# A change to a kernel

A Trainium2 kernel in raw Bass. Each change is traced through the code before it is run; then its result is given, and at the end why.

## The inputs

The reference program's inputs, by name, type and shape:

~~~text
x: float32 [1250, 768]
src: int32 [21250]
dst: int32 [21250]
edge_weight1: float32 [21250, 1]
L0_gnn_W_ah: float32 [768, 768]
L0_gnn_b_ah: float32 [768]
L0_gnn_W0: float32 [768, 768]
L0_gnn_a_src0: float32 [4, 192]
L0_gnn_a_dst0: float32 [4, 192]
L0_gnn_b0: float32 [768]
L0_gnn_W1: float32 [768, 768]
L0_gnn_a_src1: float32 [4, 192]
L0_gnn_a_dst1: float32 [4, 192]
L0_gnn_b1: float32 [768]
L0_gnn_W2: float32 [768, 768]
L0_gnn_a_src2: float32 [4, 192]
L0_gnn_a_dst2: float32 [4, 192]
L0_gnn_b2: float32 [768]
L0_gnn_W_out: float32 [2304, 768]
L0_gnn_b_out: float32 [768]
L0_mix_w_qkv: float32 [2304, 768]
L0_mix_w_proj: float32 [768, 768]
L0_mix_b_proj: float32 [768]
L0_mix_proj_mat: float32 [256, 64]
L0_ffn_switch_w: float32 [768, 8]
L0_ffn_switch_b: float32 [8]
L0_ffn_w1: float32 [8, 768, 384]
L0_ffn_b1: float32 [8, 384]
L0_ffn_w2: float32 [8, 384, 768]
L0_ffn_b2: float32 [8, 768]
~~~

## The kernel

This version passes the check below. Parts that the changes do not touch are left out, as marked.

~~~python
import itertools
from contextlib import ExitStack
import concourse.bass as bass
from concourse import mybir
ALU = mybir.AluOpType
ACT = mybir.ActivationFunctionType
AX = mybir.AxisListType
F32 = mybir.dt.float32
BF16 = mybir.dt.bfloat16
I32 = mybir.dt.int32
U32 = mybir.dt.uint32
U16 = mybir.dt.uint16
N, D, E = 1250, 768, 21250
P = 128
NT = -(-N // P)
# ... lines 16 to 29 left out
EXPERTS, F = 8, 384
# ... lines 31 to 33 left out
EP = 125
# ... lines 35 to 57 left out
PARTS = ((0, 105), (105, 195))
WIDEST = PARTS[0][1]
SLOT_TILES = 2 * EXPERTS
NOWHERE = 4096.0
COUNT_RATE, FIRST_EDGE_RATE, EDGE_RATE, ATTENTION_RATE = 0.6, 1.1, 0.6, 0.5
def rows(t):
    return min(P, N - t * P)
def at(t):
    return slice(t * P, t * P + rows(t))
# ... lines 67 to 275 left out
def row_block(block):
# ... lines 277 to 290 left out
    def one(name):
        return lambda i: [(name, 2 * NT * block + i)]
    yield from in_step([(7, store), (0, load), (4, whole(*(("row_turn",) if block else ("row_turn", "x_in2")))),
                        (6, whole(*(() if block else ("x_bias",)))), (6, one("row_mm")), (5, whole("row_split")),
                        (7, one("row_add"))], 2 * NT, ticks=2)
# ... lines 296 to 300 left out
def last_order():
    u0 = NT * LAYERS
    def one(name):
        return lambda t: [(name, t)]
    def loads(t):
        yield "row_in", u0 + t
        if t in (2, 5, 8):
            yield "w1_in", t // 3
            yield "w2_in", t // 3
            yield "b2_in", t // 3
    def new_x(t):
        yield "row_mm", 2 * (u0 + t) + 1
        yield "row_add", 2 * (u0 + t) + 1
        yield "new_x", t
        yield "new_norm", t
        yield "rows_out", t
    def choose(t):
        yield "logits", t
# ... lines 319 to 326 stand in the diff
    for j in range(4):
        yield "slots_in", j
        yield "own", next(own)
    for e in range(EXPERTS + 1):
        if e < EXPERTS:
            for j in range(2 * e, 2 * e + 2):
                yield "slots_turn", j
                if j + 4 < SLOT_TILES:
                    yield "slots_in", j + 4
                for t in itertools.islice(own, 3):
                    yield "own", t
            yield "hidden", e
            if e == 0:
                for i in range(3, WEIGHT_SETS):
                    yield "w1_in", i
                    yield "w2_in", i
# ... lines 343 to 346 left out
        if e:
            yield "expert_out", e - 1
            if e - 1 + WEIGHT_SETS < EXPERTS:
                yield "w2_in", e - 1 + WEIGHT_SETS
            if e - 1 + 3 < EXPERTS:
                yield "b2_in", e - 1 + 3
# ... lines 353 to 360 left out
        self.engine, self.signals, self.passed = engine, signals, {}
    def wait_ge(self, name, value):
        if self.passed.get(name, 0) < value:
            self.engine.wait_ge(self.signals[name], TAKEN_OVER[name][1] + value if name in TAKEN_OVER else value)
            self.passed[name] = value
SIGNALS = """
set_up pool_set keys edge_cols_in bias_col_in x_in0 x_in1 table_zero same_key placed scatter0 scatter1 ln_stat ln_root
xn_ready turned turned_hi turned_lo w_in0 w_in1 w_in2 w_hi w_lo a_in0 a_in1 wa_sum x1_mm x1_relu x1_hi x1_lo h_set
h_mm h_hi asd_in h_out0 h_out1 h_out2 as_turned as_row as_rows_out as_low_in feats_zero feats_in feats_hi feats_lo
v_set v_mm v_copy v_out0 v_out1 qk_mm qk_square qk_hi qk_lo norm_mm diag_in qk_out0 qk_out1 top_mm k_max top_v top_pe
# ... lines 371 to 377 stand in the diff
""".split()
TAKEN_OVER = {
    "shift_in0": ("x_in0", 80), "shift_in1": ("x_in1", 80),
    "bg_in0": ("a_in0", 64), "bg_in1": ("bias_col_in", 16), "v_in0": ("edge_cols_in", 32),
# ... lines 382 to 393 left out
def program(nc, x, src_rows, dst_rows, src_cols, dst_cols, W_ah, b_ah, Wg, a_src, a_dst, bg, W_out, b_out,
            wT_qkv, wT_proj, b_proj, projT, switch_w, switch_b, w1, b1_cols, w2, b2, out):
    ctx = ExitStack()
    with ctx:
        T, V, A, G = nc.tensor, nc.vector, nc.scalar, nc.gpsimd
        sem = {name: ctx.enter_context(nc.semaphore(name)) for name in SIGNALS}
        sem.update({name: sem[first] for name, (first, _) in TAKEN_OVER.items()})
        bank = [ctx.enter_context(nc.psum_tensor(f"bank{i}", [128, 512], F32)) for i in range(8)]
# ... lines 402 to 410 left out
        mixed_rows = dram("mixed_rows", (N, D))
# ... lines 412 to 414 left out
        base = 16512
        cursor = [base]
# ... lines 417 to 421 left out
        def put(name, shape, dt=F32):
            t = nc.alloc_sbuf_tensor_at(name, shape, dt, offset=cursor[0])
            cursor[0] += size(shape, dt)
            return t
# ... lines 426 to 428 left out
        r_spent = cursor[0]
# ... lines 430 to 434 left out
        over = cursor[0]
        count = put("count", [P, NT, N], U16)
        after_count = cursor[0]
        cursor[0] = over
        cols = [put(f"edge_cols{i}", [EP, CHUNKS], I32) for i in range(2)]
# ... lines 440 to 444 left out
        spare_i, spare = put("spare_i", [EP, 1], I32), put("spare", [EP, 1])
        assert cursor[0] <= after_count
        cursor[0] = over
        w1s, w2s = [put("w1_0", [128, KD, F])], [put("w2_0", [128, KF, D])]
        pm = put("pm", [P, 8, NT])
# ... lines 450 to 462 stand in the diff
        cursor[0] = at_logits
        iota_i = put("iota_i", [P, WIDEST], I32)
        r_a = cursor[0] = after_count
        xs = put("xs", [P, NT, D])
        r_b = cursor[0]
        cursor[0] = r_a
        x1T = [put(f"x1T_{p}", [128, KD, N], BF16) for p in ("hi", "lo")]
        assert cursor[0] <= r_b
        cursor[0] = r_a
        absent = put("absent", [P, NT, N], BF16)
        att1 = put("att1", [P, NT, 128])
        assert cursor[0] <= r_b
        cursor[0] = r_a
# ... lines 476 to 478 left out
        assert cursor[0] <= r_b
        cursor[0] = r_a
        sT_high = put("sT_high", [128, KD // 2, SLOTS])
        sr = [put(f"sr{i}", [P, D]) for i in range(3)]
        assert cursor[0] <= r_b
        cursor[0] = r_b
        wacc = put("wacc", [P, NT, D])
        x2 = wacc
        r_c = cursor[0]
        cursor[0] = r_b
        base_row = [put(f"base_row{i}", [P, D]) for i in range(4)]
        cursor[0] = r_b
        xnT = [put(f"xnT_{p}", [128, KD, N], BF16) for p in ("hi", "lo")]
        assert cursor[0] <= r_c
        cursor[0] = r_b
# ... lines 494 to 498 left out
        cursor[0] = r_b
# ... lines 500 to 503 left out
        cursor[0] = r_c
        wg = [[put(f"wg{i}_{p}", [128, KD, WIDE], BF16) for p in ("hi", "lo")] for i in range(2)]
        r_d = cursor[0]
        cursor[0] = r_c
# ... lines 508 to 512 left out
        cursor[0] = r_c
# ... lines 514 to 516 left out
        cursor[0] = r_c
# ... lines 518 to 522 left out
        cursor[0] = r_c
        xf = put("xf", [P, NT, D])
        mi = [put(f"mi{i}", [P, D]) for i in range(2)]
        assert cursor[0] <= r_d
        cursor[0] = r_c
# ... lines 528 to 530 left out
        cursor[0] = r_d
# ... lines 532 to 539 left out
        after = cursor[0]
        cursor[0] = r5
# ... lines 542 to 548 left out
        cursor[0] = r_d
        sT_low = put("sT_low", [128, KD // 2, SLOTS])
        after_features = cursor[0]
        cursor[0] = r_d
        w_o.insert(0, [put(f"w_o0_{p}", [128, KD, D], BF16) for p in ("hi", "lo")])
        assert cursor[0] <= after_features
        cursor[0] = r_d
        pr, ro = put("pr", [P, N]), put("ro", [P, N])
        mate, won = put("mate", [P, N], BF16), put("won", [P, N], BF16)
        even, win = put("even", [P, P], BF16), put("win", [P, P], BF16)
        cnt = put("cnt", [P, 3, NT])
# ... lines 560 to 568 stand in the diff
        qf = [put(f"qf{i}", [128, 2 * MT, P]) for i in range(4)]
        context = put("context", [128, MT, 2, HD + 1])
        q_max, q_shift = put("q_max", [P, NT, 2]), put("q_shift", [P, NT, 2])
        inv = put("inv", [P, 2, 2])
        assert cursor[0] <= after_features
        cursor[0] = after_features
        hb1 = put("hb1", [P, NT, HW])
        rb1 = [put(f"shift_b1{j}", [P, N]) for j in range(2)]
        assert cursor[0] <= r_e
        cursor[0] = r_e
        h_out = [put(f"h_row{i}", [P, GH, HW]) for i in range(3)]
        r_f = cursor[0]
        cursor[0] = r_e
        hb = [put("hb0", [P, NT, HW]), hb1]
        bgh = [put(f"bgh{i}", [P, GC]) for i in range(2)]
        assert cursor[0] <= r_f
        cursor[0] = after_features
        w1s.append(put("w1_1", [128, KD, F]))
        w2s.append(put("w2_1", [128, KF, D]))
# ... lines 588 to 590 left out
        assert cursor[0] <= r_f
        cursor[0] = r_f
        att = [put("att0", [P, NT, 128]), att1]
        cursor[0] = r_f
# ... lines 595 to 601 left out
        after = cursor[0]
        assert cursor[0] <= 229368
        cursor[0] = r_f
        as_row_sb = put("as_row", [8 * LAYERS, N])
        cursor[0] = r_f
        orow = [put(f"orow{i}", [128, D]) for i in range(2)]
        assert cursor[0] <= r_g
        cursor[0] = r_turned
        orow += [put(f"orow{i}", [128, D]) for i in (2, 3)]
        cursor[0] = r_g
        bo = put("bo", [P, D])
        cursor[0] = r_g
        w1s += [put("w1_2", [128, KD, F]), w1_3, w1_4]
        w2s += [put("w2_2", [128, KF, D]), w2_3, w2_4]
# ... lines 616 to 621 stand in the diff
        identP = ident[0:P, 0:P]
        half_bank = [b[:, :].bitcast(BF16) for b in bank]
        def ident_of(t):
            return ident[0:rows(t), 0:rows(t)]
        def by_tiles(d, t0, t1):
# ... lines 627 to 681 left out
        def tensor_program(engine):
# ... lines 683 to 791 left out
            def top_turn(_):
                pe.wait_ge("top_v", 1)
                T.transpose(bank[5][0:1, 0:P], top[0:P, 0:1], identP).then_inc(sem["top_pe"], 1)
# ... lines 795 to 863 left out
            def q_out(pair, b):
# ... lines 865 to 867 left out
                for u in range(2):
# ... lines 869 to 872 left out
                    for hh in range(2):
                        for m in range(MT):
                            ins = T.matmul(ov[0:R, u, hh, :], qf[q % 4][:, hh * MT + m, 0:R], context[:, m, hh, :],
                                           start=u == 0 and hh == 0 and m == 0, stop=m == MT - 1,
                                           skip_group_check=True)
# ... lines 878 to 904 left out
            def f_turn(t):
                R = rows(t)
                pe.wait_ge("acc_copied", 3 * 2 * LH)
                pe.wait_ge("xf_ready", t + 1)
                for g in range(2):
                    pe.wait_ge("f_hi", 2 * t + g - 1)
# ... lines 911 to 914 left out
            def logits(t):
                R = rows(t)
                pe.wait_ge("switch_in", 32)
                pe.wait_ge("f_hi", 2 * t + 2)
                pe.wait_ge("rank_rows", t)
                for k in range(KD):
                    ins = T.matmul(bank[2][0:R, 0:EXPERTS], fT[t % 2][:, k, 0:R], sw[:, k, :], start=k == 0,
                                   stop=k == KD - 1)
                ins.then_inc(sem["logit_mm"], 1)
            def rank_turn(t):
                R = rows(t)
                pe.wait_ge("route_v", ROUTE_STEPS * (t + 1))
                for a in range(2):
                    ins = T.transpose(bank[2][0:P, a * P:a * P + R], pm[0:R, 1 + a, t:t + 1].broadcast_to([R, P]),
                                      ident_of(t))
                ins.then_inc(sem["rank_turned"], 1)
            def beat_(t):
                R = rows(t)
                pe.wait_ge("ranks", 1 + RANK_STEPS * t + 2)
                pe.wait_ge("row_sum", 2 * NT * LAYERS)
                for u in range(t):
                    for a, beaten in enumerate((mate, won)):
                        ins = T.matmul(bank[7][0:P, u:u + 1], beaten[0:R, at(u)], signs[0:R, a:a + 1],
                                       start=t == 1 and a == 0, stop=t == NT - 1 and a == 1, skip_group_check=True)
# ... lines 939 to 951 stand in the diff
                for g in range(2):
                    pe.wait_ge("slots_lo" if g else "slots_hi", j)
                    for k in range(3):
                        kk = 3 * g + k
                        ins = T.transpose(bank[2 + g][:, k * n:(k + 1) * n],
                                          sr[j % 4][0:n, kk * 128:(kk + 1) * 128], ident[0:n, 0:n])
                    ins.then_inc(sem["slots_turned"], 1)
            def hidden(e):
# ... lines 960 to 962 left out
                for f in range(KF):
                    i = KF * e + f
                    pe.wait_ge("gelu", i - 1)
                    for k in range(KD):
                        ins = T.matmul(bank[i % 2][:, 0:CAP], w1s[e % WEIGHT_SETS][:, k, f * 128:(f + 1) * 128],
                                       sT_of(k)[:, e * CAP:(e + 1) * CAP], start=k == 0, stop=k == KD - 1)
                    ins.then_inc(sem["hid_mm"], 1)
            def expert_out(e):
                pe.wait_ge("gelu", KF * (e + 1))
                pe.wait_ge(f"w2_in{e % WEIGHT_SETS}", 16 * (e // WEIGHT_SETS + 1))
                for part, (r0, r1) in enumerate(PARTS):
# ... lines 974 to 980 left out
            mine = dict(keys_turn=keys_turn, turn=turn, x1=x1, h=h, as_rows=as_rows_, v=v, qk=qk, norms=norms, k_top=k_top, top_turn=top_turn, top_spread=top_spread,
                        count_turn=count_turn, gather=gather, dash=dash, k_sum=k_sum, q_turn=q_turn, q_out=q_out,
                        row_turn=row_turn, row_mm=row_mm, f_turn=f_turn, logits=logits,
                        rank_turn=rank_turn, beat=beat_, map=map_, slots_turn=slots_turn, hidden=hidden, expert_out=expert_out)
# ... lines 985 to 987 left out
        def vector_program(engine):
# ... lines 989 to 995 left out
            def keys(_):
                ve.wait_ge("edge_cols_in", 32)
                V.scalar_tensor_tensor(key_c[:, :], cols[0][:, :], float(N), cols[1][:, :], ALU.mult,
                                       ALU.add).then_inc(sem["keys"], 1)
                ve.wait_ge("pool_set", 5)
                V.tensor_copy(spare[:, :], spare_i[:, :]).then_inc(sem["keys"], 1)
            def ln_stats(b):
# ... lines 1003 to 1016 left out
                V.tensor_scalar(v, v, LN_EPS, None, ALU.add).then_inc(sem["ln_stat"], 1)
# ... lines 1018 to 1020 left out
                V.tensor_tensor(u, v, r, ALU.mult).then_inc(sem["ln_stat"], 1)
                ve.wait_ge("ln_stat", n + 3)
                V.tensor_tensor(u, u, r, ALU.mult).then_inc(sem["ln_stat"], 1)
                ve.wait_ge("ln_stat", n + 4)
                V.tensor_scalar(u, u, -0.5, 1.5, ALU.mult, ALU.add).then_inc(sem["ln_stat"], 1)
                ve.wait_ge("ln_stat", n + 5)
                V.tensor_tensor(r, r, u, ALU.mult).then_inc(sem["ln_stat"], 1)
            def norm(t):
# ... lines 1029 to 1031 left out
                V.tensor_scalar(xn[t % 2][0:R, :], xs[0:R, t, :], stats[0:R, t, 12:13], stats[0:R, t, 14:15],
                                ALU.subtract, ALU.mult).then_inc(sem["xn_ready"], 1)
            def turn(t):
                R = rows(t)
                for g in range(2):
# ... lines 1037 to 1040 left out
                    V.tensor_tensor(xnT[1][:, ks, at(t)], ps, xnT[0][:, ks, at(t)],
                                    ALU.subtract).then_inc(sem["turned_lo"], 1)
            def w_split(j):
                buf, parts = w_views(j)
                ve.wait_ge("w_hi", j + 1)
                V.tensor_tensor(parts[1], buf, parts[0], ALU.subtract).then_inc(sem["w_lo"], 1)
# ... lines 1047 to 1069 left out
            def x1(n):
# ... lines 1071 to 1073 left out
                V.tensor_tensor(x1T[1][:, m, c0:c1], x1f[n % 2][:, 0:c1 - c0], x1T[0][:, m, c0:c1],
                                ALU.subtract).then_inc(sem["x1_lo"], 1)
# ... lines 1076 to 1086 left out
            def as_rows_(_):
                for t in range(NT):
                    R = rows(t)
                    ve.wait_ge("as_turned", t + 1)
                    V.tensor_copy(as_row_sb[:, at(t)], bank[6 + t % 2][0:8 * LAYERS, 0:R]).then_inc(sem["as_row"], 1)
                ve.wait_ge("asd_in", NT * LAYERS)
                for l in range(LAYERS):
                    V.tensor_scalar(as_low[:, :, 4 * l:4 * l + 4], asd[:, :, 8 * l:8 * l + 4], SLOPE - 1.0, None,
                                    ALU.mult).then_inc(sem["as_low_in"], 1)
# ... lines 1096 to 1130 left out
            def norms(m):
                n = m // NC
                which, pair = 1 - n % 2, n // 2
# ... lines 1134 to 1151 left out
            def top_spread(_):
# ... lines 1153 to 1156 left out
                V.tensor_scalar(k_shift[:, :, :], diag[:, 1, :, :], top[0:P, 2:3], -1.0, ALU.add,
                                ALU.mult).then_inc(sem["top_v"], 1)
            def count_(t):
# ... lines 1160 to 1162 left out
                V.tensor_tensor(count[:, t, :], tb[0][:, :], tb[1][:, :], ALU.add).then_inc(sem["counted"], 1)
                ve.wait_ge("counted", 2 * t + 1)
                V.tensor_tensor(count[0:R, t, at(t)], count[0:R, t, at(t)], ident_of(t),
                                ALU.add).then_inc(sem["counted"], 1)
# ... lines 1167 to 1186 left out
            def shifts(l):
# ... lines 1188 to 1192 left out
                V.tensor_tensor(mz[:, :, :], m_col[:, ls, :].rearrange("p h t -> p t h"), ad,
                                ALU.add).then_inc(sem["shift_v"], 1)
# ... lines 1195 to 1199 left out
                V.tensor_tensor(shift[:, :, 0:GH], ad, ms[:, :, :], ALU.subtract).then_inc(sem["shift_v"], 1)
                V.scalar_tensor_tensor(shift[:, :, GH:2 * GH], ad, SLOPE, ms[:, :, :], ALU.mult,
                                       ALU.subtract).then_inc(sem["shift_v"], 1)
# ... lines 1203 to 1221 left out
            def weigh(i):
# ... lines 1223 to 1226 left out
                V.scalar_tensor_tensor(e, e, 1.0, count[:, 2 * pair:2 * pair + 2, ns], ALU.min,
                                       ALU.mult).then_inc(sem["edge_w"], 1)
# ... lines 1229 to 1240 left out
            def q_exp(pair, t):
# ... lines 1242 to 1252 left out
                V.scalar_tensor_tensor(q_shift[0:R, t, :], q_max[0:R, t, :], -1.0, diag[0:R, 0, t, 2 * pair:2 * pair + 2],
                                       ALU.mult, ALU.subtract).then_inc(sem["q_max"], 1)
# ... lines 1255 to 1263 left out
            def out_split(jj):
                ve.wait_ge("out_hi", jj + 1)
                V.tensor_tensor(w_o[jj // KD % 2][1][:, jj % KD, :], st2[jj % 2][:, :],
                                w_o[jj // KD % 2][0][:, jj % KD, :], ALU.subtract).then_inc(sem["out_lo"], 1)
            def x_bias(u):
# ... lines 1269 to 1271 left out
                V.tensor_tensor(xr[u % 2][0:R, :], xr[u % 2][0:R, :], bp[0:R, :], ALU.add).then_inc(sem["x_biased"], 1)
            def row_split(u):
                R = rows(u % NT)
                for g in range(2):
# ... lines 1276 to 1280 left out
                    if u < NT:
                        V.tensor_tensor(lo, ps, hi, ALU.subtract).then_inc(sem["row_lo"], 1)
                    else:
                        V.scalar_tensor_tensor(lo, ps, 0.0, hi, ALU.max, ALU.subtract).then_inc(sem["row_lo"], 1)
            def row_add(i):
# ... lines 1286 to 1291 left out
                if block == 0:
                    ve.wait_ge("x_biased", u + 1)
                    V.tensor_tensor(xr[u % 2][0:R, cs], b, xr[u % 2][0:R, cs], ALU.add).then_inc(sem["row_sum"], 1)
                elif block == 1:
# ... lines 1296 to 1298 left out
                    V.tensor_tensor(wacc[0:R, t, cs], b, bo[0:R, cs], ALU.add).then_inc(sem["row_sum"], 1)
                else:
                    ve.wait_ge("row_sum", i - 2 * NT + 1)
                    V.tensor_tensor(wacc[0:R, t, cs], b, wacc[0:R, t, cs], ALU.add).then_inc(sem["row_sum"], 1)
            def expert_setup(_):
                ve.wait_ge("iotas", 3)
# ... lines 1305 to 1319 stand in the diff
                V.bn_stats(st[:, 6:12], xt[:, D // 2:D]).then_inc(sem["x2"], 1)
                ve.wait_ge("x2", 3 * t + 2)
                V.bn_aggr(st[:, 12:14], st[:, 0:12]).then_inc(sem["x2"], 1)
            def new_norm(t):
# ... lines 1324 to 1326 left out
                ve.wait_ge("x2", 3 * (t + 1))
                V.tensor_scalar(v, v, LN_EPS, None, ALU.add).then_inc(sem["x2_norm"], 1)
                ve.wait_ge("x2_root", t + 1)
                V.reciprocal(r, u).then_inc(sem["x2_norm"], 1)
                ve.wait_ge("x2_norm", n + 2)
                V.tensor_tensor(u, v, r, ALU.mult).then_inc(sem["x2_norm"], 1)
                ve.wait_ge("x2_norm", n + 3)
                V.tensor_tensor(u, u, r, ALU.mult).then_inc(sem["x2_norm"], 1)
                ve.wait_ge("x2_norm", n + 4)
                V.tensor_scalar(u, u, -0.5, 1.5, ALU.mult, ALU.add).then_inc(sem["x2_norm"], 1)
                ve.wait_ge("x2_norm", n + 5)
                V.tensor_tensor(r, r, u, ALU.mult).then_inc(sem["x2_norm"], 1)
                ve.wait_ge("x2_norm", n + 6)
                V.tensor_scalar(xf[0:R, t, :], x2[0:R, t, :], stats3[0:R, t, 12:13], stats3[0:R, t, 14:15],
                                ALU.subtract, ALU.mult).then_inc(sem["xf_ready"], 1)
            def logits(t):
# ... lines 1343 to 1345 left out
                ve.wait_ge("iota_f", 3)
                V.tensor_tensor(lg[0:R, t, :], bank[2][0:R, 0:EXPERTS], sbias[0:R, :],
                                ALU.add).then_inc(sem["route_v"], 1)
            def route(t):
# ... lines 1350 to 1352 left out
                most, prob, which, total = (pm[0:R, i, t:t + 1] for i in (0, 1, 2, 7))
                ve.wait_ge("route_v", n + 1)
                V.tensor_reduce(most, lt, AX.X, ALU.max).then_inc(sem["route_v"], 1)
                ve.wait_ge("iota_f", 2)
                ve.wait_ge("route_v", n + 2)
                V.tensor_scalar(et, lt, most, None, ALU.subtract).then_inc(sem["route_v"], 1)
                V.scalar_tensor_tensor(lt, lt, most, iota8[0:R, :], ALU.is_lt, ALU.max).then_inc(sem["route_v"], 1)
                ve.wait_ge("route_v", n + 4)
                V.tensor_reduce(which, lt, AX.X, ALU.min).then_inc(sem["route_v"], 1)
                ve.wait_ge("route_exp", t + 1)
                V.tensor_reduce(total, et, AX.X, ALU.add).then_inc(sem["route_v"], 1)
                ve.wait_ge("route_v", n + 6)
                V.reciprocal(prob, total).then_inc(sem["route_v"], 1)
            def rank(t):
# ... lines 1367 to 1369 left out
                prob, which = pm[0:R, 1, t:t + 1], pm[0:R, 2, t:t + 1]
                if t == 0:
# ... lines 1372 to 1374 left out
                    V.memset(cnt[:, :, :], 0.0).then_inc(sem["ranks"], 1)
                ve.wait_ge("rank_rows", t + 1)
                ve.wait_ge("ranks", n)
                ve.wait_ge("beat", t - 1)
                V.tensor_scalar(mate[0:R, 0:hi], ro[0:R, 0:hi], which, None, ALU.is_equal).then_inc(sem["ranks"], 1)
                ve.wait_ge("ranks", n + 1)
                for p0, p1, op, j in ((0, lo, ALU.is_ge, 0), (lo, hi, ALU.is_gt, 1)):
                    if p1 > p0:
                        ins = V.scalar_tensor_tensor(won[0:R, p0:p1], pr[0:R, p0:p1], prob, mate[0:R, p0:p1], op,
                                                     ALU.mult, accum_out=cnt[0:R, j, t:t + 1])
                ins.then_inc(sem["ranks"], 1)
                V.scalar_tensor_tensor(even[0:R, 0:R], pr[0:R, lo:hi], prob, mate[0:R, lo:hi], ALU.is_equal,
                                       ALU.mult).then_inc(sem["ranks"], 1)
                ve.wait_ge("pool_set", 10)
                ve.wait_ge("ranks", n + 3)
                V.scalar_tensor_tensor(win[0:R, 0:R], even[0:R, 0:R], 1.0, earlier[0:R, 0:R], ALU.mult, ALU.mult,
                                       accum_out=cnt[0:R, 2, t:t + 1]).then_inc(sem["ranks"], 1)
            def ranked(_):
                ve.wait_ge("ranks", RANK_STEPS * NT + 1)
                V.tensor_reduce(pm[:, 3, :], cnt[:, :, :].rearrange("p a t -> p t a"), AX.X,
                                ALU.add).then_inc(sem["slotted"], 1)
                ve.wait_ge("beat", NT - 1)
                ve.wait_ge("slotted", 1)
                V.tensor_tensor(pm[:, 3, 0:NT - 1], pm[:, 3, 0:NT - 1], bank[7][:, 0:NT - 1],
                                ALU.add).then_inc(sem["slotted"], 1)
                ve.wait_ge("slotted", 2)
# ... lines 1401 to 1436 stand in the diff
                e, s0, n = slots_of(j)
                ve.wait_ge("slots_turned", 2 * j + 2)
                V.tensor_copy(sT_high[:, :, s0:s0 + n],
                              bank[3][:, 0:3 * n].rearrange("p (k n) -> p k n", k=3)).then_inc(sem["slots_lo"], 1)
            def expert_out(e):
                ve.wait_ge(f"b2_in{e % 3}", 16 * (e // 3 + 1))
                for part, (r0, r1) in enumerate(PARTS):
# ... lines 1444 to 1446 left out
                    for half, cs in halves_of(D):
                        i = 4 * e + 2 * part + half
                        ve.wait_ge("out2_mm", i + 1)
                        V.tensor_tensor(orow[o][0:n, cs], bank[4 + i % 4][0:n, 0:HROWS], b2r[e % 3][0:n, cs],
                                        ALU.add).then_inc(sem["expert_row"], 1)
# ... lines 1452 to 1454 left out
                    ve.wait_ge("mapped", 3)
                    V.scalar_tensor_tensor(orow[o][0:n, :], orow[o][0:n, :], gate[0:n, j:j + 1], base_row[j % 4][0:n, :],
                                           ALU.mult, ALU.add).then_inc(sem["ended"], 1)
            mine = dict(edge_z=edge_z, keys=keys, ln_stats=ln_stats, norm=norm, turn=turn, w_split=w_split, h_set=h_set,
# ... lines 1459 to 1463 left out
                        rank=rank, ranked=ranked, mapped=mapped, own=own_, slots_turn=slots_turn,
# ... lines 1465 to 1468 left out
        def scalar_program(engine):
# ... lines 1470 to 1642 left out
            def new_norm(t):
                se.wait_ge("x2_norm", 6 * t + 1)
                A.activation(stats3[:, t, 15:16], stats3[:, t, 13:14], ACT.Sqrt).then_inc(sem["x2_root"], 1)
            def f_turn(t):
                R = rows(t)
                se.wait_ge("logit_mm", t - 1)
                for g in range(2):
                    se.wait_ge("f_turned", 2 * t + g + 1)
                    A.activation(fT[t % 2][:, 3 * g:3 * g + 3, 0:R],
                                 bank[g][:, 0:3 * P].rearrange("p (k n) -> p k n", k=3)[:, :, 0:R],
                                 ACT.Copy).then_inc(sem["f_hi"], 1)
            def route(t):
                R = rows(t)
                se.wait_ge("route_v", ROUTE_STEPS * t + 3)
                A.activation(ex[0:R, t, :], ex[0:R, t, :], ACT.Exp).then_inc(sem["route_exp"], 1)
            def rank_turn(t):
                R = rows(t)
                se.wait_ge("row_mm", 2 * NT * LAYERS)
                se.wait_ge("rank_turned", t + 1)
                for a, row in enumerate((pr, ro)):
                    ins = A.activation(row[:, at(t)], bank[2][0:P, a * P:a * P + R], ACT.Copy)
                ins.then_inc(sem["rank_rows"], 1)
# ... lines 1665 to 1686 left out
        def gpsimd_program(engine):
            ge = Waits(engine, sem)
            G.memset(ident[:, :], 0.0).then_inc(sem["pool_set"], 1)
            ge.wait_ge("pool_set", 1)
            G.affine_select(out=ident[:, :], in_=ident[:, :], compare_op=ALU.not_equal, fill=1.0, base=0,
                            pattern=[[-1, 128]], channel_multiplier=1).then_inc(sem["pool_set"], 1)
            G.memset(later[:, :], 1.0).then_inc(sem["pool_set"], 1)
            ge.wait_ge("pool_set", 3)
            G.affine_select(out=later[:, :], in_=later[:, :], compare_op=ALU.is_ge, fill=LATER, base=0,
                            pattern=[[1, EP]], channel_multiplier=-1).then_inc(sem["pool_set"], 1)
            G.iota(spare_i[:, :], pattern=[[0, 1]], base=N * N, channel_multiplier=1).then_inc(sem["pool_set"], 1)
            def edges_in(_):
# ... lines 1699 to 1702 left out
                for table in tables:
# ... lines 1704 to 1706 left out
                    G.dma_start(table[N * N:, :], none[0:EP, 0:1]).then_inc(sem["table_zero"], 16)
                G.memset(halves[:, :], 1.0).then_inc(sem["pool_set"], 1)
                ge.wait_ge("pool_set", 6)
                G.affine_select(out=halves[:, 0:1], in_=halves[:, 0:1], compare_op=ALU.is_ge, fill=0.0, base=63,
                                pattern=[[0, 1]], channel_multiplier=-1).then_inc(sem["pool_set"], 1)
                ge.wait_ge("pool_set", 7)
                G.affine_select(out=halves[:, 1:2], in_=halves[:, 1:2], compare_op=ALU.is_ge, fill=0.0, base=-64,
                                pattern=[[0, 1]], channel_multiplier=1).then_inc(sem["pool_set"], 1)
            def place_(q):
                ge.wait_ge("table_zero", 32 * TABLES)
                ge.wait_ge("placed", q + 1)
                for c in range(q * CP, min((q + 1) * CP, CHUNKS)):
                    i = c % TABLES
                    ge.wait_ge(f"scatter{i}", 16 * (c // TABLES))
                    G.indirect_dma_start(tables[i], bass.IndirectOffsetOnAxis(place[:, c:c + 1], axis=0),
                                         amount16[:, c:c + 1], None, compute_op=ALU.add).then_inc(sem[f"scatter{i}"], 16)
            def finish(H):
# ... lines 1724 to 1728 left out
                for ws, R in groups:
                    v = nb[0:R, ws, 0:GC]
                    ins = G.tensor_tensor(v, v, rinv[0:R, half, ws].unsqueeze(2).broadcast_to([R, ws.stop - ws.start, GC]),
                                          ALU.mult)
                ins.then_inc(sem["node_scaled"], 1)
                ge.wait_ge("node_scaled", H + 1)
                for ws, R in groups:
                    v = nb[0:R, ws, 0:GC]
                    ins = G.tensor_tensor(v, v, bgh[lh % 2][0:R, :].unsqueeze(1).broadcast_to([R, ws.stop - ws.start, GC]),
                                          ALU.add)
                ins.then_inc(sem["node_bias"], 1)
            def expert_setup(_):
# ... lines 1741 to 1747 stand in the diff
                G.affine_select(out=earlier[:, :], in_=earlier[:, :], compare_op=ALU.is_gt, fill=0.0, base=0,
                                pattern=[[-1, P]], channel_multiplier=1).then_inc(sem["pool_set"], 1)
            def slots_in(j):
                n = slots_of(j)[2]
                ge.wait_ge("rows_out", 32 * NT)
                ge.wait_ge("mapped", 1)
                ge.wait_ge("slots_turned", 2 * (j - 3))
                G.indirect_dma_start(sr[j % 4][0:n, :], None, xf_rows,
                                     bass.IndirectOffsetOnAxis(from_row[0:n, j:j + 1], axis=0)
                                     ).then_inc(sem[f"slots_in{j % 4}"], 16)
            def base_in(j):
                n = slots_of(j)[2]
                ge.wait_ge("own_out", 16 * NT)
                ge.wait_ge("ended", j - 3)
                G.indirect_dma_start(base_row[j % 4][0:n, :], None, x2_rows,
                                     bass.IndirectOffsetOnAxis(from_row[0:n, j:j + 1], axis=0)
                                     ).then_inc(sem[f"base_in{j % 4}"], 16)
            def expert_out(e):
                for j in range(2 * e, 2 * e + 2):
                    n = slots_of(j)[2]
                    ge.wait_ge("mapped", 2)
                    ge.wait_ge("ended", j + 1)
                    G.indirect_dma_start(out, bass.IndirectOffsetOnAxis(to_row[0:n, j:j + 1], axis=0),
# ... lines 1771 to 1777 left out
        def sync_program(engine):
# ... lines 1779 to 1783 left out
            def x_in(_):
                for t in range(NT):
                    S.dma_start(xs[0:rows(t), t, :], x[at(t), :]).then_inc(sem[f"x_in{t // BATCH}"], 16)
# ... lines 1787 to 1799 left out
            def h(i):
# ... lines 1801 to 1803 left out
                S.dma_start(h_rows[l, at(t), :, :], h_out[i % 3][0:rows(t), :, :]).then_inc(sem[f"h_out{i % 3}"], 16)
# ... lines 1805 to 1925 left out
            def x_in2(u):
                sy.wait_ge(f"mixed_out{u % 2}", 16 * (u // 2))
                S.dma_start(xr[u % 2][0:rows(u), :], x[at(u), :]).then_inc(sem[f"x_again{u % 2}"], 16)
            def mix_store(u):
                sy.wait_ge("row_sum", 2 * u + 2)
                S.dma_start(mixed_rows[at(u), :], xr[u % 2][0:rows(u), :]).then_inc(sem[f"mixed_out{u % 2}"], 16)
            def attention_over():
                sy.wait_ge("node_out0", 16 * LH)
                sy.wait_ge("node_out1", 32 * LH)
# ... lines 1935 to 1939 left out
            def rows_over():
                sy.wait_ge("rows_out", 32 * NT)
                sy.wait_ge("own", NT)
# ... lines 1943 to 1952 left out
            def w2_in(e):
                i = e % WEIGHT_SETS
                if e == 3:
                    rows_over()
                sy.wait_ge("out2_mm", 4 * (e - WEIGHT_SETS + 1))
                S.dma_start(w2s[i][:, :, :], w2[e].rearrange("(k p) d -> p k d", p=128)).then_inc(sem[f"w2_in{i}"], 16)
            def b2_in(e):
# ... lines 1960 to 1971 stand in the diff
                S.dma_start(xf_rows[at(t), :], xf[0:R, t, :]).then_inc(sem["rows_out"], 16)
                S.dma_start(x2_rows[at(t), :], x2[0:R, t, :]).then_inc(sem["rows_out"], 16)
            def own_(t):
                sy.wait_ge("own", t + 1)
                S.dma_start(out[at(t), :], x2[0:rows(t), t, :]).then_inc(sem["own_out"], 16)
            mine = dict(edges_in=edges_in, x_in=x_in, w_load=w_load, w_part=w_part, a_in=a_in, h=h, as_rows=as_rows_,
                        feats_in=feats_in, v=v, qk_store=qk_store, count=count_, ab_in=ab_in, shifts=shifts,
# ... lines 1979 to 1985 stand in the diff
            sy.wait_ge("own_out", 16 * NT)
            for o in range(OUT_ROWS):
                sy.wait_ge(f"expert_out{o}", 16 * (SLOT_TILES // OUT_ROWS))
        block = ctx.enter_context(nc.Block())
# ... lines 1990 to 1995 left out
def kernel(**inputs):
# ... lines 1997 to 2001 left out
    laid = {
        "x": g["x"], "src_rows": g["src"], "dst_rows": g["dst"],
        "src_cols": g["src"].reshape(CHUNKS, EP).T, "dst_cols": g["dst"].reshape(CHUNKS, EP).T,
        "W_ah": g["L0_gnn_W_ah"], "b_ah": g["L0_gnn_b_ah"].reshape(KD, 128).T,
# ... lines 2006 to 2028 left out
~~~

## The check

Each version is built for the chip and then run in the instruction-level simulator with its race detector on. The run must end, and the outputs must be finite and agree with the reference within bounds. A version can fail by a data race, a semaphore race, a deadlock, NaN or inf, wrong values, a read of memory that it has not written, or a refusal by the build. The simulator fills memory that was never written with NaN and refuses most reads of bytes that still belong to an earlier tile.

## Change 1, to the kernel above

~~~diff
--- before.py
+++ after.py
@@ -319,8 +319,8 @@
         yield "route", t
     yield from in_step([(0, loads), (1, lambda t: [("row_turn", u0 + t), ("row_split", u0 + t)]),
                         (2, lambda t: [("row_mm", 2 * (u0 + t)), ("row_add", 2 * (u0 + t))]),
-                        (3, one("f_turn")), (4, one("rank_turn")), (5, one("beat")), (2, new_x), (3, choose),
-                        (4, one("rank"))], NT)
+                        (1, one("mixed_in")), (3, one("f_turn")), (4, one("rank_turn")), (5, one("beat")),
+                        (4, one("rank")), (2, new_x), (3, choose)], NT)
     for name in ("ranked", "map", "mapped"):
         yield name, 0
     own = iter(range(NT))
@@ -371,7 +371,7 @@
 tab_in0 tab_in1 counted count_copied count_turned absent_in ab_in0 ab_in1 edge_max shift_v shift_turned
 shift_out node_bias node_out0 node_out1 mix_bias_in x_biased b1_in bo_in switch_in w1_in0
 w1_in1 w1_in2 w1_in3 w1_in4 w2_in0 w2_in1 w2_in2 w2_in3 w2_in4 b2_in0 b2_in1 b2_in2 mixed_in0 mixed_in1 x2 x2_norm
-x2_root xf_ready f_hi route_v route_exp rank_turned rank_rows ranks beat slotted rows_out map_mm mapped own own_out base_in0 base_in1 base_in2 base_in3 ended slots_in0 slots_in1
+x2_root xf_ready f_hi route_v route_exp rank_turned rank_rows ranks beat slotted rows_out map_mm mapped own own_out mixed_in2 base_in0 base_in1 base_in2 base_in3 ended slots_in0 slots_in1
 slots_in2 slots_in3 slots_turned slots_hi slots_lo gelu out2_mm expert_row expert_out0 expert_out1 expert_out2
 expert_out3 iotas iota_f keys_turned ident_half k_in0
 k_in1 h_in0 h_in1 k_feat edge_z node_scaled
@@ -450,13 +450,15 @@
         b1c = put("b1c", [128, EXPERTS, KF])
         sw, sbias = put("sw", [128, KD, EXPERTS]), put("sbias", [P, EXPERTS])
         iota8i, iota8 = put("iota8i", [P, EXPERTS], I32), put("iota8", [P, EXPERTS])
-        idx_i, idx = put("idx_i", [P, NT], I32), put("idx", [P, NT])
+        idx_i, idx = put("idx_i", [P, 2, NT], I32), put("idx", [P, 2, NT], BF16)
+        rank16, tile16 = put("rank16", [P, NT], BF16), put("tile16", [P, NT], BF16)
+        share16 = put("share16", [P, 3, NT], BF16)
         at_logits = cursor[0]
         lg, ex = put("lg", [P, NT, EXPERTS]), put("ex", [P, NT, EXPERTS])
         earlier = put("earlier", [P, P])
         stats3 = put("stats3", [P, NT, 16])
         b2r = [put("b2r0", [128, D])]
-        iota_row = put("iota_row", [P, WIDEST])
+        iota_row = put("iota_row", [P, WIDEST], BF16)
         to_row, from_row = (put(name, [P, SLOT_TILES], U32) for name in ("to_row", "from_row"))
         gate = put("gate", [P, SLOT_TILES])
         assert cursor[0] <= after_count
@@ -560,9 +562,9 @@
         signs = put("signs", [P, 2], BF16)
         assert cursor[0] <= after_features
         cursor[0] = r_d
-        on_row = put("on_row", [P, NT, WIDEST])
-        on_tile = put("on_tile", [P, NT, SLOT_TILES])
-        in_tile = put("in_tile", [P, NT, 2 * SLOT_TILES])
+        on_row = put("on_row", [P, NT, WIDEST], BF16)
+        on_tile = put("on_tile", [P, NT, SLOT_TILES], BF16)
+        in_tile = put("in_tile", [P, 5, NT, SLOT_TILES], BF16)
         assert cursor[0] <= after_features
         cursor[0] = r_d
         ef = [put(f"ef{i}", [P, 2, FEATS]) for i in range(4)]
@@ -616,6 +618,9 @@
         assert cursor[0] <= after
         cursor[0] = r_spent
         hT = [put(f"hT{i}", [128, KF, CAP]) for i in range(2)]
+        assert cursor[0] <= over
+        cursor[0] = r_spent
+        mi.append(put("mi2", [P, D]))
         assert cursor[0] <= over
         cursor[0] = r_zero
         sr.append(put("sr3", [P, D]))
@@ -939,13 +944,16 @@
                 if t:
                     ins.then_inc(sem["beat"], 1)
             def map_(_):
-                pe.wait_ge("slotted", 10)
                 pe.wait_ge("row_sum", 2 * NT * (LAYERS + 1))
-                for t in range(NT):
-                    R = rows(t)
-                    ins = T.matmul(bank[5][0:WIDEST, 0:2 * SLOT_TILES], on_row[0:R, t, :], in_tile[0:R, t, :],
-                                   start=t == 0, stop=t == NT - 1)
-                ins.then_inc(sem["map_mm"], 1)
+                for a, which in enumerate(((0, 1), (2, 3, 4))):
+                    pe.wait_ge("slotted", 9 + 7 * a)
+                    for t in range(NT):
+                        R = rows(t)
+                        for i in which:
+                            ins = T.matmul(bank[5 + a][0:WIDEST, 0:SLOT_TILES], on_row[0:R, t, :], in_tile[0:R, i, t, :],
+                                           start=t == 0 and i == which[0], stop=t == NT - 1 and i == which[-1],
+                                           skip_group_check=True)
+                    ins.then_inc(sem["map_mm"], 1)
             def slots_turn(j):
                 n = slots_of(j)[2]
                 pe.wait_ge(f"slots_in{j % 4}", 16 * (j // 4 + 1))
@@ -1305,15 +1313,15 @@
                 V.memset(stats3[:, :, :], 1.0)
                 V.memset(pm[:, :, :], 0.0)
                 V.tensor_scalar(iota8[:, :], iota8i[:, :], 1.0 / EXPERTS, None, ALU.mult).then_inc(sem["iota_f"], 1)
-                V.tensor_scalar(idx[:, :], idx_i[:, :], -NOWHERE, None, ALU.add).then_inc(sem["iota_f"], 1)
+                V.tensor_copy(idx[:, :, :], idx_i[:, :, :]).then_inc(sem["iota_f"], 1)
                 V.tensor_copy(iota_row[:, :], iota_i[:, :]).then_inc(sem["iota_f"], 1)
             def new_x(t):
                 R = rows(t)
                 st = stats3[0:R, t, :]
                 xt = x2[0:R, t, :]
                 ve.wait_ge("row_sum", 2 * (NT * LAYERS + t + 1))
-                ve.wait_ge(f"mixed_in{t % 2}", 16 * (t // 2 + 1))
-                V.scalar_tensor_tensor(xt, wacc[0:R, t, :], 0.0, mi[t % 2][0:R, :], ALU.max,
+                ve.wait_ge(f"mixed_in{t % 3}", 16 * (t // 3 + 1))
+                V.scalar_tensor_tensor(xt, wacc[0:R, t, :], 0.0, mi[t % 3][0:R, :], ALU.max,
                                        ALU.add).then_inc(sem["x2"], 1)
                 ve.wait_ge("x2", 3 * t + 1)
                 V.bn_stats(st[:, 0:6], xt[:, 0:D // 2])
@@ -1401,36 +1409,48 @@
                 V.tensor_scalar(pm[:, 4, :], pm[:, 3, :], float(CAP), None, ALU.is_lt).then_inc(sem["slotted"], 1)
                 V.tensor_scalar(pm[:, 6, :], pm[:, 3, :], float(WIDEST), None, ALU.is_ge).then_inc(sem["slotted"], 1)
                 ve.wait_ge("slotted", 4)
-                V.scalar_tensor_tensor(pm[:, 5, :], pm[:, 6, :], -float(WIDEST), pm[:, 3, :], ALU.mult,
+                V.scalar_tensor_tensor(rank16[:, :], pm[:, 6, :], -float(WIDEST), pm[:, 3, :], ALU.mult,
                                        ALU.add).then_inc(sem["slotted"], 1)
-                V.scalar_tensor_tensor(pm[:, 7, :], pm[:, 2, :], float(SLOT_TILES), pm[:, 6, :], ALU.mult,
+                V.scalar_tensor_tensor(tile16[:, :], pm[:, 2, :], float(SLOT_TILES), pm[:, 6, :], ALU.mult,
                                        ALU.add).then_inc(sem["slotted"], 1)
                 ve.wait_ge("slotted", 6)
+                V.tensor_tensor(on_tile[:, :, :], iota_row[:, 0:SLOT_TILES].unsqueeze(1).broadcast_to([P, NT, SLOT_TILES]),
+                                tile16[:, :].unsqueeze(2).broadcast_to([P, NT, SLOT_TILES]),
+                                ALU.is_equal).then_inc(sem["slotted"], 1)
                 V.tensor_tensor(on_row[:, :, :], iota_row[:, :].unsqueeze(1).broadcast_to([P, NT, WIDEST]),
-                                pm[:, 5, :].unsqueeze(2).broadcast_to([P, NT, WIDEST]),
+                                rank16[:, :].unsqueeze(2).broadcast_to([P, NT, WIDEST]),
                                 ALU.is_equal).then_inc(sem["slotted"], 1)
-                V.tensor_tensor(on_tile[:, :, :], iota_row[:, 0:SLOT_TILES].unsqueeze(1).broadcast_to([P, NT, SLOT_TILES]),
-                                pm[:, 7, :].unsqueeze(2).broadcast_to([P, NT, SLOT_TILES]),
-                                ALU.is_equal).then_inc(sem["slotted"], 1)
-                ve.wait_ge("slotted", 8)
-                for a, of_token in enumerate((idx[:, :], pm[:, 1, :])):
-                    V.tensor_tensor(in_tile[:, :, a * SLOT_TILES:(a + 1) * SLOT_TILES], on_tile[:, :, :],
-                                    of_token.unsqueeze(2).broadcast_to([P, NT, SLOT_TILES]),
-                                    ALU.mult).then_inc(sem["slotted"], 1)
+                ve.wait_ge("slotted", 7)
+                def of_tile(i, what):
+                    return V.tensor_tensor(in_tile[:, i, :, :], on_tile[:, :, :],
+                                           what.unsqueeze(2).broadcast_to([P, NT, SLOT_TILES]), ALU.mult)
+                of_tile(0, idx[:, 0, :])
+                of_tile(1, idx[:, 1, :]).then_inc(sem["slotted"], 1)
+                V.tensor_copy(share16[:, 0, :], pm[:, 1, :]).then_inc(sem["slotted"], 1)
+                ve.wait_ge("slotted", 10)
+                V.tensor_tensor(pm[:, 0, :], pm[:, 1, :], share16[:, 0, :], ALU.subtract).then_inc(sem["slotted"], 1)
+                ve.wait_ge("slotted", 11)
+                V.tensor_copy(share16[:, 1, :], pm[:, 0, :]).then_inc(sem["slotted"], 1)
+                ve.wait_ge("slotted", 12)
+                V.tensor_tensor(share16[:, 2, :], pm[:, 0, :], share16[:, 1, :], ALU.subtract).then_inc(sem["slotted"], 1)
+                ve.wait_ge("slotted", 13)
+                for i in range(3):
+                    of_tile(2 + i, share16[:, i, :]).then_inc(sem["slotted"], 1)
                 V.tensor_tensor(pm[:, 5, :], pm[:, 4, :], pm[:, 1, :], ALU.mult).then_inc(sem["slotted"], 1)
-                ve.wait_ge("slotted", 11)
+                ve.wait_ge("slotted", 17)
                 V.tensor_tensor(pm[:, 6, :], pm[:, 1, :], pm[:, 5, :], ALU.subtract).then_inc(sem["slotted"], 1)
             def mapped(_):
-                at_tile, share = bank[5][0:WIDEST, 0:SLOT_TILES], bank[5][0:WIDEST, SLOT_TILES:2 * SLOT_TILES]
+                at_tile, share = (bank[5 + a][0:WIDEST, 0:SLOT_TILES] for a in range(2))
                 ve.wait_ge("map_mm", 1)
                 V.tensor_scalar(from_row[0:WIDEST, :], at_tile, NOWHERE + 0.25, N - 0.75, ALU.add,
                                 ALU.min).then_inc(sem["mapped"], 1)
                 V.tensor_scalar(to_row[0:WIDEST, :], at_tile, NOWHERE + 0.25, None, ALU.add).then_inc(sem["mapped"], 1)
+                ve.wait_ge("map_mm", 2)
                 V.tensor_copy(gate[0:WIDEST, :], share).then_inc(sem["mapped"], 1)
             def own_(t):
                 R = rows(t)
                 ve.wait_ge("rows_out", 32 * NT)
-                ve.wait_ge("slotted", 12)
+                ve.wait_ge("slotted", 18)
                 V.scalar_tensor_tensor(x2[0:R, t, :], xf[0:R, t, :], pm[0:R, 6, t:t + 1], x2[0:R, t, :], ALU.mult,
                                        ALU.add).then_inc(sem["own"], 1)
             def slots_turn(j):
@@ -1741,7 +1761,8 @@
                 ge.wait_ge("node_out0", 16 * LH)
                 ge.wait_ge("node_out1", 32 * LH)
                 G.iota(iota8i[:, :], pattern=[[1, EXPERTS]], base=0, channel_multiplier=0).then_inc(sem["iotas"], 1)
-                G.iota(idx_i[:, :], pattern=[[P, NT]], base=0, channel_multiplier=1).then_inc(sem["iotas"], 1)
+                G.iota(idx_i[:, 0, :], pattern=[[P, NT]], base=-int(NOWHERE), channel_multiplier=0)
+                G.iota(idx_i[:, 1, :], pattern=[[0, NT]], base=0, channel_multiplier=1).then_inc(sem["iotas"], 1)
                 G.iota(iota_i[:, :], pattern=[[1, WIDEST]], base=0, channel_multiplier=0).then_inc(sem["iotas"], 1)
                 G.memset(earlier[:, :], 1.0).then_inc(sem["pool_set"], 1)
                 ge.wait_ge("pool_set", 9)
@@ -1960,12 +1981,13 @@
                 attention_over()
                 sy.wait_ge("expert_row", 4 * (e - 2))
                 S.dma_start(b2r[e % 3][:, :], b2[e].partition_broadcast(128)).then_inc(sem[f"b2_in{e % 3}"], 16)
-            def new_x(t):
-                R = rows(t)
+            def mixed_in(t):
+                R = rows(t)
+                attention_over()
                 sy.wait_ge("mixed_out0", 16 * HALF)
                 sy.wait_ge("mixed_out1", 16 * HALF)
-                sy.wait_ge("x2", 3 * (t - 2) + 1)
-                S.dma_start(mi[t % 2][0:R, :], mixed_rows[at(t), :]).then_inc(sem[f"mixed_in{t % 2}"], 16)
+                sy.wait_ge("x2", 3 * (t - 3) + 1)
+                S.dma_start(mi[t % 3][0:R, :], mixed_rows[at(t), :]).then_inc(sem[f"mixed_in{t % 3}"], 16)
             def rows_out(t):
                 R = rows(t)
                 sy.wait_ge("xf_ready", t + 1)
@@ -1979,7 +2001,7 @@
                         head_in=head_in, finish=finish, pair_in=pair_in, divide=divide,
                         mix_bias=mix_bias, out_load=out_load, row_in=row_in, x_in2=x_in2,
                         mix_store=mix_store, expert_setup=expert_setup, out_bias_in=out_bias_in, w1_in=w1_in,
-                        w2_in=w2_in, b2_in=b2_in, new_x=new_x, rows_out=rows_out, own=own_)
+                        w2_in=w2_in, b2_in=b2_in, mixed_in=mixed_in, rows_out=rows_out, own=own_)
             for name, *where in ORDER:
                 if name in mine:
                     mine[name](*where)
~~~

### Trace

1. The hunks, in order.
- Order list: adds `(1, one("mixed_in"))`; moves `(4, one("rank"))` ahead of `new_x` and `choose`.
- `SIGNALS`: adds `mixed_in2`.
- SBUF under `over`: `idx_i`, `idx` become [P,2,NT], `idx` bf16; new `rank16`, `tile16`, `share16`; `iota_row` bf16.
- At `r_d`: `on_row`, `on_tile` bf16; `in_tile` [P,5,NT,16] bf16.
- `mi2` [P,D] at `r_spent`, over `hT`.
- PE `map_`: two groups, bank 5 and bank 6, waits `slotted` 9 and 16, `map_mm` reaches 2.
- Vector: `idx` copy; `new_x` reads `mi[t % 3]`.
- Vector `ranked`, `mapped`, `own_`: new `slotted` counts, `pm[:, 0]` reused, `gate` from bank 6.
- GpSimd: two iotas into `idx_i`, one increment.
- Sync: `new_x` renamed `mixed_in`, three buffers, `attention_over()` added; name changed in `mine`.

2. `slotted` count. Reduce 1, bank 7 add 2, `is_lt` 3, `is_ge` 4, `rank16` 5, `tile16` 6, `on_tile` 7, `on_row` 8, `of_tile(1)` 9, `share16[0]` 10, `pm[:, 0]` 11, `share16[1]` 12, `share16[2]` 13, `of_tile(2..4)` 14 to 16, `pm[:, 5]` 17, `pm[:, 6]` 18. PE waits 9 + 7a = 9 and 16; `own_` waits 18. Each same-engine read has its wait: 6, 7, 10, 11, 12, 13, 17. `of_tile(0)` has no increment of its own; the Trainium skill ("PSUM — Partial Sum Buffer") states that the VectorE queue is strict FIFO, and increment 9 rides on the next instruction. All increments come from one engine, so each value has one meaning. The counts agree.

3. Reuse of `pm[:, 0]`. It held `most`, last read in `route(NT-1)`. `rank_turn(9)` waits `route_v` for all of route 9, ScalarE then raises `rank_rows` 10, and `rank(9)` waits for it before `ranked`. The overwrite is ordered. `pm[:, 5]` is now written once, with no earlier reader in `ranked`.

4. Values. NT = 10. `idx[:, 0, t]` = 128t − 4096 = −128·(32 − t), from −4096 to −2944; the factor 23..32 fits the bf16 significand. `idx[:, 1]` = p ≤ 127, exact. Their sum in fp32 PSUM is 128t + p − 4096, the old `idx`. `iota_row` ≤ 104 and `tile16` = 2e + {0,1} ≤ 15 are exact. `rank16` is exact to 256; larger values round but stay above 104 and match nothing. The three `share16` parts carry about 24 bits of `prob`; multiplied by 0/1 they are unchanged. Rows 98..127 of tile 9 hold the memset 0 and the matmuls read `0:R` only. No numerical loss follows.

5. The iotas. `ve.wait_ge("iotas", 3)` counts `iota8i`, `idx_i[:, 1]`, `iota_i`: three, as before. The write to `idx_i[:, 0, :]` carries no increment. Each Q7 core writes its own 16 partitions of both in order, and the increments of the second and third iota follow. The two writes cover disjoint bytes (0..39 and 40..79). A detector that orders by queue accepts it; a small risk remains.

6. Bank 5 group. 20 bf16 matmuls, K = R, M = 105, N = 16, `start` on the first only, fp32 output. Legal operands, both bf16. The read waits `map_mm` 1.

7. Bank 6, a new user before the experts. Were earlier readers done? `map_` keeps `pe.wait_ge("row_sum", 2 * NT * (LAYERS + 1))`, which covers every `row_add`. `beat_` uses bank 7, `logits` and `rank_turn` bank 2, ScalarE `f_turn` reads banks 0 and 1. The banks of `row_turn` are left out; `row_mm` depends on `row_split`, so the same wait lies after those reads. While PE writes bank 6 Vector reads bank 5, a different bank. `gate` waits `map_mm` 2. The later writer is PE `expert_out(0)`, part 1, `bank[4 + i % 4]` with i = 2. Is the `gate` copy ordered before it? PE waits `gelu` 3, after `hidden(0)`, which needs `sT_high` from Vector `slots_turn`, queued after `mapped` and after `own_` instructions. The wait lines of `hidden` are left out, but the same chain guarded bank 5, and `slots_lo` is raised by an instruction behind the copy in the Vector queue.

8. Does the order deadlock? `in_step` is left out; the lags read as item t at tick t + lag, in list order. At tick s Vector now runs `row_split(s-1)`, `row_add(s-2)`, `rank(s-4)`, `new_x(s-2)` parts, `choose(s-3)`. `rank(s-4)` waits `rank_rows` s−3, from ScalarE behind PE `rank_turn(s-4)`, listed earlier in the tick, which waits `route(s-4)` of tick s−1. It waits `beat` t−1, that is `beat(s-5)`, listed earlier, needing `rank(s-5)` of tick s−1. PE's second `row_mm(s-2)` and `logits(s-3)` come later and feed only later Vector work. No cycle.

9. Sync queue. `mixed_in(t)` is issued at tick t+1 and read at tick t+2. Its wait is `x2` ≥ 3(t−3)+1: t = 0..2 give −8, −5, −2 and are skipped by `passed.get(name, 0) < value`; t = 3 waits 1, the read of `mi[0]` in `new_x(0)` at tick 2; t = 9 waits 19, `new_x(6)`. All are earlier ticks. Vector waits `mixed_in{t % 3}` ≥ 16(t//3 + 1): t = 3 gives 32 on `mixed_in0`, t = 9 gives 64. A second DMA on one semaphore starts only after the first was waited for and consumed. `mixed_out` and `node_out` come from earlier blocks.

10. `mi[0]`, `mi[1]` over `wg` at `r_c`. The first load now comes at tick 1, before any `x2` wait, but the old load for t = 0, 1 had no effective `x2` wait either. The waits are the old ones plus `attention_over()`.

11. `mi2` at `r_spent`. Size 3072 B; `hT` there is 2·3·195·4 = 4680 B in fp32 by the default dtype, so `cursor[0] <= over` holds. Who owns those bytes earlier? Lines 430 to 434 are left out. `attention_over()` precedes the first write, t = 2. `hT` is written at `gelu`, after `hidden(0)`, far behind `new_x(8)`, the last read of `mi2`, through `x2`, `xf_ready` and the route chain. `r_turned`, holding `orow2`, `orow3`, is not printed; those are written later still. Whether a tile there (such as a constant) is read during the last block cannot be seen. `mi.append` gives index 2, as `mi` has two entries.

12. Space. Growth under `over` is 40 + 20 + 20 + 60 − 210 B, negative before padding, inside `count`'s 25000 B. At `r_d`: 2100 + 320 + 1600 = 4020 B against 6120 B before. `on_row` overlaps `pr` no further than before, after `beat` 9 and `ranks` waits. One more semaphore is added; the total is not counted here.

13. Weighing. No printed line gives a certain fault: counts, waits, values and banks agree. The riskiest new access is the DMA into `mi2` over `r_spent`, closed by `attention_over()` in `mixed_in` as far as is printed; next come the two instructions without increments and the semaphore count. The forecast is a pass, with a data race the likeliest alternative.

Verdict before the run: it passes the check (chance of passing: 70 in 100).

### Result

The version passed the check. It also gave the right result on a Trainium2 chip.

## Why change 1 passed

A near version failed with a data race:

~~~text
PsumBankConflict: PSUM bank conflict (core 0): DVE READ(bank5) and the earlier PE WRITE(bank5) both use PSUM bank 5, partitions 0-31, and nothing orders them: the earlier instruction is PE instruction #7284 and engine DVE is only synchronized with PE instructions through #7264.
Prior Instruction I-8725 :  PE Matmult out=[dt.float32@bank5_set+16:[[512, 105], [1, 16]]] in=[dt.bfloat16@in_tile_210_set+576:[[800, 128], [1, 16]], dt.bfloat16@on_row_208_set+630:[[1050, 128], [1, 105]]] start_tensor_calc=False stop_tensor_calc=False tile_size=(128, 128) tile_position=(0, 0) 
[cut]
~~~

From that version to this one:

~~~diff
--- before.py
+++ after.py
@@ -946,11 +946,11 @@
             def map_(_):
                 pe.wait_ge("row_sum", 2 * NT * (LAYERS + 1))
-                for a, (which, c) in enumerate((((0, 1), 0), ((2, 3, 4), SLOT_TILES))):
+                for a, which in enumerate(((0, 1), (2, 3, 4))):
                     pe.wait_ge("slotted", 9 + 7 * a)
                     for t in range(NT):
                         R = rows(t)
                         for i in which:
-                            ins = T.matmul(bank[5][0:WIDEST, c:c + SLOT_TILES], on_row[0:R, t, :], in_tile[0:R, i, t, :],
-                                           start=t == 0 and i == 0, stop=t == NT - 1 and i == which[-1],
+                            ins = T.matmul(bank[5 + a][0:WIDEST, 0:SLOT_TILES], on_row[0:R, t, :], in_tile[0:R, i, t, :],
+                                           start=t == 0 and i == which[0], stop=t == NT - 1 and i == which[-1],
                                            skip_group_check=True)
                     ins.then_inc(sem["map_mm"], 1)
@@ -1441,5 +1441,5 @@
                 V.tensor_tensor(pm[:, 6, :], pm[:, 1, :], pm[:, 5, :], ALU.subtract).then_inc(sem["slotted"], 1)
             def mapped(_):
-                at_tile, share = bank[5][0:WIDEST, 0:SLOT_TILES], bank[5][0:WIDEST, SLOT_TILES:2 * SLOT_TILES]
+                at_tile, share = (bank[5 + a][0:WIDEST, 0:SLOT_TILES] for a in range(2))
                 ve.wait_ge("map_mm", 1)
                 V.tensor_scalar(from_row[0:WIDEST, :], at_tile, NOWHERE + 0.25, N - 0.75, ALU.add,
~~~

The likeliest place to break was the split of `map_` into two groups, each with its own `map_mm` increment. `mapped` waits only `ve.wait_ge("map_mm", 1)` before reading `at_tile`, so VectorE reads the first group's result while TensorE may still run the 30 matmuls of the second group (NT = 10, `which` = (2, 3, 4)). The change stays right because `bank[5 + a]` sends the second group to bank 6, and `gate` reads it only after `ve.wait_ge("map_mm", 2)`.

The near version wrote the second group to `bank[5][0:WIDEST, c:c + SLOT_TILES]` with c = 16. Its message names that write: `bank5_set+16`, `in_tile` offset 576 = 3·160 + 6·16 and `on_row` offset 630 = 6·105, so i = 3, t = 6. The unordered DVE read of bank 5 is likely the `from_row` or `to_row` instruction.

The rule comes from the Trainium skill ("PSUM — Partial Sum Buffer"), which states that two engines on one bank and 32-partition quadrant collide even at disjoint columns, raising an error and returning wrong data. The message agrees as to the bank and the quadrant. The near version on a chip: not run.

The original kernel also held both results in bank 5. There one group wrote both halves, and its single `map_mm` increment followed the last matmul.

The trace in hindsight. Step 7 decided it: "While PE writes bank 6 Vector reads bank 5, a different bank", with `gate` behind `map_mm` 2. 

The pass settles, for the checker, the instructions without increments (steps 2 and 5), the semaphore total (step 12) and the load into `mi2` (step 11). Step 13 ranked `mi2` riskiest; the near version shows the bank split was the live risk.

Steps 7 to 11 rested partly on left-out lines: the waits of `hidden` and the banks of `row_turn`, a guessed reading of `in_step` (the ticks of steps 8 to 10), the other tiles at `r_c`, and the tiles at `r_spent`.

To carry over. When one matmul group is split in two so that a reader can start after the first increment, check which PSUM bank and quadrant the second group writes during that read. Disjoint columns of the same bank do not separate the two engines; a different bank, or a wait on the last increment, does.
